# A change to a kernel

A Trainium2 kernel in raw Bass. Each change is traced through the code before it is run; then its result is given, and at the end why.

## The inputs

From the reference program:

~~~python
kernel_name = 'mk_cond_resid_d2_seqx_r2_c74ad0'
~~~

The reference program's inputs, by name, type and shape:

~~~text
x: float32 [16, 512, 512]
itok_B_0_8: int32 [16]
itok_B_0_7: int32 [16]
L0_cond_W1: float32 [10, 512, 128]
L0_cond_b1: float32 [10, 128]
L0_cond_W2: float32 [10, 128, 512]
L0_cond_b2: float32 [10, 512]
L0_cond_gamma: float32 [10, 512]
L0_cond_beta: float32 [10, 512]
L1_cond_W1: float32 [512, 2048]
L1_cond_b1: float32 [2048]
L1_cond_W2: float32 [2048, 384]
L1_cond_b2: float32 [384]
L1_cond_We: float32 [8, 2048, 128]
L1_cond_be: float32 [8, 128]
~~~

## The kernel

This version passes the check below.

~~~python
import numpy as np
import concourse.bass as bass
from concourse import mybir
P = 128
class Batch:
    def __init__(self, reg, offset):
        self.reg, self.offset = reg, offset
    def index(self):
        return self.reg + self.offset
    def count(self, per_batch, extra):
        return self.reg * per_batch + (self.offset * per_batch + extra)
def build(nc, xT, x, lang, expert, a_w1, a_b1, a_w2, a_b2, a_gamma, a_beta,
          m_w1, m_b1, m_w2, m_b2, m_we, m_be, out):
    f32, f32r, i32 = mybir.dt.float32, mybir.dt.float32r, mybir.dt.int32
    ALU, ACT = mybir.AluOpType, mybir.ActivationFunctionType
    EPS = 1e-5
    BATCHES, TOK, D = x.shape
    HID = m_b1.shape[0] * m_b1.shape[1]
    SHARED, PART = m_w2.shape[1], m_we.shape[-1]
    LANGS, EXPERTS = a_w1.shape[0], m_we.shape[0]
    KC = D // P
    TT = TOK // P
    HC = HID // P
    LAG = 2
    PAIRS = HC // 2
    def sb(name, shape, dt=f32):
        return nc.alloc_sbuf_tensor(name, shape, dt)
    w1_hi, w1_lo = (sb(f"w1_{h}", [P, HC, KC, P], f32r) for h in ("hi", "lo"))
    w2_hi, w2_lo = (sb(f"w2_{h}", [P, HC, D], f32r) for h in ("hi", "lo"))
    x1T_hi, x1T_lo = (sb(f"x1T_{h}", [P, KC, TOK], f32r) for h in ("hi", "lo"))
    g_raw = sb("g_raw", [P, 2, TOK])
    g_hi, g_lo = (sb(f"g_{h}", [P, 2, TOK], f32r) for h in ("hi", "lo"))
    x1 = sb("x1", [P, TT, D])
    resid = sb("resid", [P, TT, D])
    expert_raw = sb("expert_raw", [P, 2, 2, PART])
    m_bias = sb("m_bias", [P, D])
    m_b1_sb = sb("m_b1_sb", [P, HC])
    xT_raw = sb("xT_raw", [P, 2, TOK])
    xT_hi, xT_lo = (sb(f"xT_{h}", [P, 2, TOK], f32r) for h in ("hi", "lo"))
    x_sb = sb("x_sb", [P, TT, D])
    u = sb("u", [P, 2, D])
    a_w_raw = sb("a_w_raw", [P, 2, D])
    aw1_hi, aw1_lo = (sb(f"aw1_{h}", [P, KC, P], f32r) for h in ("hi", "lo"))
    aw2_hi, aw2_lo = (sb(f"aw2_{h}", [P, D], f32r) for h in ("hi", "lo"))
    h0_raw = xT_raw[:, 0, :]
    h0_hi, h0_lo = (sb(f"h0_{h}", [P, TOK], f32r) for h in ("hi", "lo"))
    b2_bc, gamma_bc, beta_bc = (sb(n, [P, D]) for n in ("b2_bc", "gamma_bc", "beta_bc"))
    a_b1_sb = sb("a_b1_sb", [P, 1])
    stats = sb("stats", [P, 6])
    mean_var = sb("mean_var", [P, 2, 2])
    var_eps = sb("var_eps", [P, 2])
    rstd = sb("rstd", [P, 2])
    spare = sb("spare", [P, 1])
    ones = sb("ones", [P, 1, 1])
    minus_half = sb("minus_half", [P, 1])
    ident = sb("ident", [P, P])
    w_raw = resid
    up = [nc.alloc_psum_tensor(f"up{n}", [P, TOK], f32) for n in range(2)]
    down = [nc.alloc_psum_tensor(f"down{t}", [P, D], f32) for t in range(TT)]
    aux = [nc.alloc_psum_tensor(f"aux{n}", [P, TOK], f32) for n in range(2)]
    def sem(name):
        return nc.alloc_semaphore(name)
    in_xT = [sem(f"in_xT{n}") for n in range(2)]
    in_x = [sem(f"in_x{t}") for t in range(TT)]
    in_aw = [sem(f"in_aw{n}") for n in range(2)]
    in_vec, in_b1, in_mb, in_const = sem("in_vec"), sem("in_b1"), sem("in_mb"), sem("in_const")
    in_e = [sem(f"in_e{n}") for n in range(2)]
    in_w = [sem(f"in_w{n}") for n in range(4)]
    out_done = [sem(f"out_done{t}") for t in range(TT)]
    pe_up, pe_down, pe_y = sem("pe_up"), sem("pe_down"), sem("pe_y")
    pe_a1, pe_a2, pe_tr = sem("pe_a1"), sem("pe_a2"), sem("pe_tr")
    act_g, act_ghi, act_xhi = sem("act_g"), sem("act_ghi"), sem("act_xhi")
    act_h0, act_h0hi, act_x1hi = sem("act_h0"), sem("act_h0hi"), sem("act_x1hi")
    dve_glo, dve_xlo, dve_h0lo, dve_x1lo = sem("dve_glo"), sem("dve_xlo"), sem("dve_h0lo"), sem("dve_x1lo")
    dve_u, dve_st, dve_mv, dve_var, dve_nrm, dve_out = (
        sem(n) for n in ("dve_u", "dve_st", "dve_mv", "dve_var", "dve_nrm", "dve_out"))
    pool_c, pool_ident, pool_aw, pool_awh = sem("pool_c"), sem("pool_ident"), sem("pool_aw"), sem("pool_awh")
    pool_xb, pool_rstd, pool_gm, pool_x1, pool_res = (
        sem(n) for n in ("pool_xb", "pool_rstd", "pool_gm", "pool_x1", "pool_res"))
    pool_eh, pool_e, pool_wh, pool_w = sem("pool_eh"), sem("pool_e"), sem("pool_wh"), sem("pool_w")
    def raw(ap):
        return ap.bitcast(f32)
    def three_passes(eng, bank, a_hi, a_lo, b_hi, b_lo, first, last):
        eng.matmul(bank, a_hi, b_hi, start=first, stop=False)
        eng.matmul(bank, a_hi, b_lo, start=False, stop=False)
        return eng.matmul(bank, a_lo, b_hi, start=False, stop=last)
    def pe_up_step(eng, i, j):
        if j >= 2:
            eng.wait_ge(act_g, i.count(HC, j - 1))
        eng.wait_ge(pool_w, 2 * j + 1)
        for k in range(KC):
            if j == 0:
                eng.wait_ge(dve_x1lo, i.count(KC, k + 1))
            last = three_passes(eng, up[j % 2][:, :], w1_hi[:, j, k, :], w1_lo[:, j, k, :],
                                x1T_hi[:, k, :], x1T_lo[:, k, :], k == 0, k == KC - 1)
        last.then_inc(pe_up, 1)
    def pe_down_step(eng, i, j):
        if j == 0:
            eng.wait_ge(dve_out, i.count(TT, 0))
        eng.wait_ge(pool_w, 2 * j + 2)
        if j % 2 == 0:
            eng.wait_ge(pool_e, i.count(PAIRS, j // 2 + 1))
        eng.wait_ge(dve_glo, i.count(HC, j + 1))
        for t in range(TT):
            s = slice(t * P, (t + 1) * P)
            last = three_passes(eng, down[t][:, :], g_hi[:, j % 2, s], g_lo[:, j % 2, s],
                                w2_hi[:, j, :], w2_lo[:, j, :], j == 0, j == HC - 1)
            if j == HC - 1:
                last.then_inc(pe_y, 1)
            elif t == TT - 1:
                last.then_inc(pe_down, 1)
    def pe_adapter_up(eng, m, k):
        if k == 0:
            eng.wait_ge(pool_aw, m.count(2, 1))
        eng.wait_ge(dve_xlo, m.count(KC, k + 1))
        three_passes(eng, aux[0][:, :], aw1_hi[:, k, :], aw1_lo[:, k, :], xT_hi[:, k % 2, :],
                     xT_lo[:, k % 2, :], k == 0, k == KC - 1).then_inc(pe_a1, 1)
    def pe_adapter_down(eng, m, t):
        if t == 0:
            eng.wait_ge(pool_aw, m.count(2, 2))
            eng.wait_ge(dve_h0lo, m.count(1, 1))
        if t >= 2:
            eng.wait_ge(dve_u, m.count(TT, t - 1))
        s = slice(t * P, (t + 1) * P)
        three_passes(eng, aux[(t + 1) % 2][:, :], h0_hi[:, s], h0_lo[:, s],
                     aw2_hi[:, :], aw2_lo[:, :], True, True).then_inc(pe_a2, 1)
    def pe_transpose(eng, m, c):
        if c == 0:
            eng.wait_ge(pool_x1, m.count(TT, TT))
        if c >= 2:
            eng.wait_ge(dve_x1lo, m.count(KC, c - 1))
        for t in range(TT):
            last = eng.transpose(aux[(c + 1) % 2][:, t * P:(t + 1) * P],
                                 x1[:, t, c * P:(c + 1) * P], ident[:, :])
        last.then_inc(pe_tr, 1)
    def act_gelu(eng, i, j):
        eng.wait_ge(pe_up, i.count(HC, j + 1))
        eng.wait_ge(dve_glo, i.count(HC, max(j - 1, 0)))
        eng.activation(g_raw[:, j % 2, :], up[j % 2][:, :], ACT.Gelu,
                       bias=m_b1_sb[:, j:j + 1]).then_inc(act_g, 1)
    def act_gelu_hi(eng, i, j):
        eng.wait_ge(act_g, i.count(HC, j + 1))
        if j >= 2:
            eng.wait_ge(pe_down, i.count(HC - 1, j - 1))
        else:
            eng.wait_ge(pe_y, i.count(TT, 0))
        eng.copy(g_hi[:, j % 2, :], g_raw[:, j % 2, :]).then_inc(act_ghi, 1)
    def act_xT_hi(eng, m, k):
        eng.wait_ge(in_xT[k % 2], m.count(16 * KC // 2, 16 * (k // 2 + 1)))
        eng.wait_ge(pe_a1, m.count(KC, max(k - 1, 0)))
        eng.copy(xT_hi[:, k % 2, :], xT_raw[:, k % 2, :]).then_inc(act_xhi, 1)
    def act_relu(eng, m):
        eng.wait_ge(pe_a1, m.count(KC, KC))
        eng.wait_ge(dve_xlo, m.count(KC, KC))
        eng.wait_ge(in_b1, m.count(16, 16))
        eng.activation(h0_raw, aux[0][:, :], ACT.Relu, bias=a_b1_sb[:, 0:1]).then_inc(act_h0, 1)
        eng.wait_ge(act_h0, m.count(1, 1))
        eng.wait_ge(pe_a2, m.count(TT, 0))
        eng.copy(h0_hi[:, :], h0_raw).then_inc(act_h0hi, 1)
    def act_x1T_hi(eng, m, c):
        eng.wait_ge(pe_tr, m.count(KC, c + 1))
        eng.wait_ge(pe_up, m.count(HC, 0))
        eng.copy(x1T_hi[:, c, :], aux[(c + 1) % 2][:, :]).then_inc(act_x1hi, 1)
    def dve_gelu_lo(eng, i, j):
        eng.wait_ge(act_ghi, i.count(HC, j + 1))
        eng.tensor_tensor(g_lo[:, j % 2, :], g_raw[:, j % 2, :], raw(g_hi[:, j % 2, :]),
                          ALU.subtract).then_inc(dve_glo, 1)
    def dve_xT_lo(eng, m, k):
        eng.wait_ge(act_xhi, m.count(KC, k + 1))
        eng.tensor_tensor(xT_lo[:, k % 2, :], xT_raw[:, k % 2, :], raw(xT_hi[:, k % 2, :]),
                          ALU.subtract).then_inc(dve_xlo, 1)
    def dve_relu_lo(eng, m):
        eng.wait_ge(act_h0hi, m.count(1, 1))
        eng.tensor_tensor(h0_lo[:, :], h0_raw, raw(h0_hi[:, :]), ALU.subtract).then_inc(dve_h0lo, 1)
    def dve_x1T_lo(eng, m, c):
        eng.wait_ge(act_x1hi, m.count(KC, c + 1))
        eng.tensor_tensor(x1T_lo[:, c, :], aux[(c + 1) % 2][:, :], raw(x1T_hi[:, c, :]),
                          ALU.subtract).then_inc(dve_x1lo, 1)
    def dve_moments(eng, m, t):
        s = t % 2
        eng.wait_ge(pe_a2, m.count(TT, t + 1))
        eng.wait_ge(pool_xb, m.count(2 * TT, 2 * t + 1))
        eng.tensor_tensor(u[:, s, :], aux[(t + 1) % 2][:, :], u[:, s, :], ALU.add).then_inc(dve_u, 1)
        eng.wait_ge(dve_u, m.count(TT, t + 1))
        eng.bn_stats(stats[:, :], u[:, s, :]).then_inc(dve_st, 1)
        eng.wait_ge(dve_st, m.count(TT, t + 1))
        eng.memset(spare[:, :], 0.0)
        eng.bn_aggr(mean_var[:, s, :], stats[:, :]).then_inc(dve_mv, 1)
        eng.wait_ge(dve_mv, m.count(TT, t + 1))
        eng.tensor_scalar(var_eps[:, s:s + 1], mean_var[:, s, 1:2], EPS, None, ALU.add).then_inc(dve_var, 1)
    def dve_normalise(eng, m, t):
        s = t % 2
        eng.wait_ge(pool_rstd, m.count(TT, t + 1))
        eng.tensor_scalar(u[:, s, :], u[:, s, :], mean_var[:, s, 0:1], rstd[:, s:s + 1],
                          ALU.subtract, ALU.mult).then_inc(dve_nrm, 1)
    def dve_output(eng, i, t):
        eng.wait_ge(pe_y, i.count(TT, t + 1))
        eng.wait_ge(pool_res, i.count(TT, t + 1))
        eng.tensor_tensor(resid[:, t, :], down[t][:, :], resid[:, t, :], ALU.add).then_inc(dve_out, 1)
    def pool_adapter_weights(eng, m, n):
        hi, lo = ((aw1_hi[:, :, :].rearrange("p k n -> p (k n)"), aw1_lo[:, :, :].rearrange("p k n -> p (k n)"))
                  if n == 0 else (aw2_hi[:, :], aw2_lo[:, :]))
        eng.wait_ge(in_aw[n], m.count(16, 16))
        eng.wait_ge(pe_a1 if n == 0 else pe_a2, m.count(KC if n == 0 else TT, 0))
        eng.tensor_tensor(hi, a_w_raw[:, n, :], ones[:, 0, :].to_broadcast([P, D]), ALU.mult).then_inc(pool_awh, 1)
        eng.wait_ge(pool_awh, m.count(2, n + 1))
        eng.tensor_tensor(lo, a_w_raw[:, n, :], raw(hi), ALU.subtract).then_inc(pool_aw, 1)
    def pool_bias(eng, m, t):
        s = t % 2
        eng.wait_ge(in_x[t], m.count(16, 16))
        if t == 0:
            eng.wait_ge(in_vec, m.count(48, 48))
        eng.wait_ge(pool_x1, m.count(TT, max(t - 1, 0)))
        eng.tensor_tensor(u[:, s, :], x_sb[:, t, :], b2_bc[:, :], ALU.add).then_inc(pool_xb, 1)
        eng.wait_ge(pool_xb, m.count(2 * TT, 2 * t + 1))
        eng.tensor_tensor(x_sb[:, t, :], x_sb[:, t, :], beta_bc[:, :], ALU.add).then_inc(pool_xb, 1)
    def pool_rsqrt(eng, m, t):
        s = t % 2
        eng.wait_ge(dve_var, m.count(TT, t + 1))
        eng.wait_ge(dve_nrm, m.count(TT, max(t - 1, 0)))
        eng.tensor_tensor(rstd[:, s:s + 1], var_eps[:, s:s + 1], minus_half[:, :], ALU.pow).then_inc(pool_rstd, 1)
    def pool_finish(eng, m, t, has_last):
        s = t % 2
        eng.wait_ge(dve_nrm, m.count(TT, t + 1))
        eng.tensor_tensor(u[:, s, :], u[:, s, :], gamma_bc[:, :], ALU.mult).then_inc(pool_gm, 1)
        eng.wait_ge(pool_gm, m.count(TT, t + 1))
        eng.wait_ge(pool_xb, m.count(2 * TT, 2 * t + 2))
        if has_last:
            eng.wait_ge(pool_res, m.count(TT, 0))
        eng.wait_ge(pe_tr, m.count(KC, 0))
        eng.tensor_tensor(x1[:, t, :], u[:, s, :], x_sb[:, t, :], ALU.add).then_inc(pool_x1, 1)
    def pool_residual(eng, i, t):
        eng.wait_ge(pool_x1, i.count(TT, TT))
        eng.wait_ge(in_mb, i.count(16, 32))
        eng.wait_ge(out_done[t], i.count(16, 0))
        eng.tensor_tensor(resid[:, t, :], x1[:, t, :], m_bias[:, :], ALU.add).then_inc(pool_res, 1)
    def pool_expert(eng, m, p, has_last):
        js, cols = slice(2 * p, 2 * p + 2), slice(SHARED, D)
        eng.wait_ge(in_e[p % 2], m.count(16 * PAIRS // 2, 16 * (p // 2 + 1)))
        if has_last:
            last = Batch(m.reg, m.offset - 1)
            if p < PAIRS - 1:
                eng.wait_ge(pe_down, last.count(HC - 1, 2 * p + 2))
            else:
                eng.wait_ge(pe_y, last.count(TT, TT))
        eng.tensor_tensor(w2_hi[:, js, cols], expert_raw[:, p % 2, :, :], ones[:, :, :].to_broadcast([P, 2, PART]), ALU.mult).then_inc(pool_eh, 1)
        eng.wait_ge(pool_eh, m.count(PAIRS, p + 1))
        eng.tensor_tensor(w2_lo[:, js, cols], expert_raw[:, p % 2, :, :], raw(w2_hi[:, js, cols]),
                          ALU.subtract).then_inc(pool_e, 1)
    def pool_weights(eng, j, n):
        slot = (2 * j + n) % 4
        if n == 0:
            src = w_raw[:, slot, :]
            hi, lo = (w[:, j, :, :].rearrange("p k n -> p (k n)") for w in (w1_hi, w1_lo))
        else:
            src = w_raw[:, slot, 0:SHARED]
            hi, lo = (w[:, j, 0:SHARED] for w in (w2_hi, w2_lo))
        eng.wait_ge(in_w[slot], 16 * ((2 * j + n) // 4 + 1))
        eng.tensor_copy(hi, src).then_inc(pool_wh, 1)
        eng.wait_ge(pool_wh, 2 * j + n + 1)
        eng.tensor_tensor(lo, src, raw(hi), ALU.subtract).then_inc(pool_w, 1)
    def load_xT(eng, m, k):
        if k < 2:
            eng.wait_ge(dve_xlo, m.count(KC, 0))
            if k == 0:
                eng.wait_ge(dve_h0lo, m.count(1, 0))
        else:
            eng.wait_ge(dve_xlo, m.count(KC, k - 1))
        eng.dma_start(xT_raw[:, k % 2, :], xT[m.index(), k, :, :]).then_inc(in_xT[k % 2], 16)
    def load_layer0(eng, m, language):
        eng.wait_ge(pool_aw, m.count(2, 0))
        eng.dma_start(a_w_raw[:, 0, :], a_w1[language, :, :]).then_inc(in_aw[0], 16)
        eng.dma_start(a_w_raw[:, 1, :], a_w2[language, :, :]).then_inc(in_aw[1], 16)
        eng.wait_ge(act_h0, m.count(1, 0))
        eng.dma_start(a_b1_sb[:, :], a_b1[language, :, :]).then_inc(in_b1, 16)
        eng.wait_ge(pool_x1, m.count(TT, 0))
        for dst, src in ((b2_bc, a_b2), (gamma_bc, a_gamma), (beta_bc, a_beta)):
            eng.dma_start(dst[:, :], src[language, :, :].to_broadcast([P, D])).then_inc(in_vec, 16)
        for t in range(TT):
            eng.dma_start(x_sb[:, t, :], x[m.index(), t * P:(t + 1) * P, :]).then_inc(in_x[t], 16)
    def load_expert(eng, m, expert_id, p):
        eng.wait_ge(pool_e, m.count(PAIRS, max(p - 1, 0)))
        eng.dma_start(expert_raw[:, p % 2, :, :], m_we[expert_id, p, :, :, :]).then_inc(in_e[p % 2], 16)
    def load_expert_bias(eng, m, expert_id):
        eng.wait_ge(pool_res, m.count(TT, 0))
        eng.dma_start(m_bias[:, SHARED:D], m_be[expert_id, :, :].to_broadcast([P, PART])).then_inc(in_mb, 16)
    def store(eng, i, t):
        eng.wait_ge(dve_out, i.count(TT, t + 1))
        eng.dma_start(out[i.index(), t * P:(t + 1) * P, :], resid[:, t, :]).then_inc(out_done[t], 16)
    def ids(eng, m):
        language = eng.value_load(lang[0:1, bass.ds(m.index(), 1)], min_val=0, max_val=LANGS - 1)
        expert_id = eng.value_load(expert[0:1, bass.ds(m.index(), 1)], min_val=0, max_val=EXPERTS - 1)
        return language, expert_id
    XT, A1, RELU, A2, LN = 1, 2, 6, 7, 8
    def pe_iteration(eng, i, m):
        for j in range(HC):
            pe_up_step(eng, i, j)
            if m:
                if A1 <= j < A1 + KC:
                    pe_adapter_up(eng, m, j - A1)
                if A2 <= j < A2 + TT:
                    pe_adapter_down(eng, m, j - A2)
                if j >= HC - 2:
                    pe_transpose(eng, m, j - (HC - 2))
            if j >= LAG:
                pe_down_step(eng, i, j - LAG)
        pe_down_step_order = range(HC - LAG, HC)
        for j in pe_down_step_order:
            if m and j == HC - LAG:
                pe_transpose(eng, m, 2)
            if m and j == HC - LAG + 1:
                pe_transpose(eng, m, 3)
            pe_down_step(eng, i, j)
    def act_iteration(eng, i, m):
        for j in range(HC):
            act_gelu(eng, i, j)
            if m and XT <= j < XT + KC:
                act_xT_hi(eng, m, j - XT)
            if m and j == RELU:
                act_relu(eng, m)
            act_gelu_hi(eng, i, j)
        if m:
            for c in range(KC):
                act_x1T_hi(eng, m, c)
    def dve_iteration(eng, i, m):
        for j in range(HC):
            if m:
                if XT <= j < XT + KC:
                    dve_xT_lo(eng, m, j - XT)
                if j == RELU:
                    dve_relu_lo(eng, m)
                if LN < j <= LN + TT:
                    dve_normalise(eng, m, j - LN - 1)
                if LN <= j < LN + TT:
                    dve_moments(eng, m, j - LN)
            dve_gelu_lo(eng, i, j)
        if m:
            for c in range(KC):
                dve_x1T_lo(eng, m, c)
        for t in range(TT):
            dve_output(eng, i, t)
    def pool_iteration(eng, i, m):
        for t in range(TT):
            pool_residual(eng, i, t)
        if not m:
            return
        for j in range(HC):
            if j < 2:
                pool_adapter_weights(eng, m, j)
            if j in (2, 3):
                pool_bias(eng, m, j - 2)
            if LN < j <= LN + TT:
                t = j - LN - 1
                pool_finish(eng, m, t, True)
                if t + 2 < TT:
                    pool_bias(eng, m, t + 2)
            if LN <= j < LN + TT:
                pool_rsqrt(eng, m, j - LN)
            if j >= 4 and j % 2 == 0:
                pool_expert(eng, m, (j - 4) // 2, True)
        for p in range((HC - 4) // 2, PAIRS):
            pool_expert(eng, m, p, True)
    def sp_iteration(eng, i, m):
        if m:
            language, expert_id = ids(eng, m)
            load_xT(eng, m, 0)
            load_xT(eng, m, 1)
            load_layer0(eng, m, language)
            load_expert(eng, m, expert_id, 0)
            load_expert(eng, m, expert_id, 1)
            load_expert_bias(eng, m, expert_id)
            load_xT(eng, m, 2)
            load_xT(eng, m, 3)
            for p in range(2, PAIRS):
                load_expert(eng, m, expert_id, p)
        for t in range(TT):
            store(eng, i, t)
    def run(eng, iteration):
        with eng.Fori(0, BATCHES - 1) as reg:
            iteration(eng, Batch(reg, 0), Batch(reg, 1))
        iteration(eng, Batch(0, BATCHES - 1), None)
    first = Batch(0, 0)
    block_ctx = nc.Block()
    with block_ctx as block:
        @block.sync
        def _(eng):
            language, expert_id = ids(eng, first)
            load_xT(eng, first, 0)
            load_xT(eng, first, 1)
            load_layer0(eng, first, language)
            load_xT(eng, first, 2)
            load_xT(eng, first, 3)
            for j in range(HC):
                for n in range(2):
                    v = 2 * j + n
                    if v >= 4:
                        eng.wait_ge(pool_w, v - 3)
                    if n == 0:
                        eng.dma_start(w_raw[:, v % 4, :], m_w1[j, :, :]).then_inc(in_w[v % 4], 16)
                    else:
                        eng.dma_start(w_raw[:, v % 4, 0:SHARED], m_w2[j * P:(j + 1) * P, :]).then_inc(in_w[v % 4], 16)
                if j % 2 == 0:
                    load_expert(eng, first, expert_id, j // 2)
                if j == 0:
                    eng.dma_start(m_b1_sb[:, :], m_b1).then_inc(in_const, 16)
                    eng.dma_start(m_bias[:, 0:SHARED], m_b2.to_broadcast([P, SHARED])).then_inc(in_mb, 16)
                    load_expert_bias(eng, first, expert_id)
            run(eng, sp_iteration)
            for t in range(TT):
                eng.wait_ge(out_done[t], 16 * BATCHES)
        @block.tensor
        def _(eng):
            for k in range(KC):
                pe_adapter_up(eng, first, k)
            for t in range(TT):
                pe_adapter_down(eng, first, t)
            eng.wait_ge(pool_ident, 1)
            for c in range(KC):
                pe_transpose(eng, first, c)
            run(eng, pe_iteration)
        @block.scalar
        def _(eng):
            for k in range(KC):
                act_xT_hi(eng, first, k)
            act_relu(eng, first)
            for c in range(KC):
                act_x1T_hi(eng, first, c)
            eng.wait_ge(in_const, 16)
            run(eng, act_iteration)
        @block.vector
        def _(eng):
            for k in range(KC):
                dve_xT_lo(eng, first, k)
            dve_relu_lo(eng, first)
            for t in range(TT + 1):
                if t > 0:
                    dve_normalise(eng, first, t - 1)
                if t < TT:
                    dve_moments(eng, first, t)
            for c in range(KC):
                dve_x1T_lo(eng, first, c)
            run(eng, dve_iteration)
        @block.gpsimd
        def _(eng):
            eng.memset(minus_half[:, :], -0.5).then_inc(pool_c, 1)
            eng.memset(ident[:, :], 0.0).then_inc(pool_c, 1)
            eng.memset(ones[:, :, :], 1.0).then_inc(pool_c, 1)
            eng.wait_ge(pool_c, 3)
            eng.affine_select(out=ident[:, :], in_=ident[:, :], compare_op=ALU.not_equal, fill=1.0,
                              base=0, pattern=[[-1, P]], channel_multiplier=1).then_inc(pool_ident, 1)
            pool_adapter_weights(eng, first, 0)
            pool_adapter_weights(eng, first, 1)
            pool_bias(eng, first, 0)
            pool_bias(eng, first, 1)
            for t in range(TT + 1):
                if t > 0:
                    pool_finish(eng, first, t - 1, False)
                    if t + 1 < TT:
                        pool_bias(eng, first, t + 1)
                if t < TT:
                    pool_rsqrt(eng, first, t)
            for j in range(HC):
                pool_weights(eng, j, 0)
                pool_weights(eng, j, 1)
                if j % 2 == 0:
                    pool_expert(eng, first, j // 2, False)
            eng.wait_ge(pool_w, 2 * HC)
            run(eng, pool_iteration)
def kernel(x, itok_B_0_8, itok_B_0_7, L0_cond_W1, L0_cond_b1, L0_cond_W2, L0_cond_b2,
           L0_cond_gamma, L0_cond_beta, L1_cond_W1, L1_cond_b1, L1_cond_W2, L1_cond_b2,
           L1_cond_We, L1_cond_be):
    import concourse.bacc as bacc
    from concourse.bass_utils import run_bass_kernel_spmd
    B, S, D = x.shape
    L, _, A = L0_cond_W1.shape
    HID = L1_cond_W1.shape[1]
    E, _, PART = L1_cond_We.shape
    KC, HC = D // P, HID // P
    c = np.ascontiguousarray
    arrays = {
        "xT": c(np.asarray(x).transpose(0, 2, 1).reshape(B, KC, P, S)),
        "x": c(x),
        "lang": c(np.asarray(itok_B_0_8).reshape(1, B)),
        "expert": c(np.asarray(itok_B_0_7).reshape(1, B)),
        "a_w1": c(np.asarray(L0_cond_W1).reshape(L, KC, P, A).transpose(0, 2, 1, 3).reshape(L, P, KC * A)),
        "a_b1": c(np.asarray(L0_cond_b1).reshape(L, A, 1)),
        "a_w2": c(L0_cond_W2),
        "a_b2": c(np.asarray(L0_cond_b2).reshape(L, 1, D)),
        "a_gamma": c(np.asarray(L0_cond_gamma).reshape(L, 1, D)),
        "a_beta": c(np.asarray(L0_cond_beta).reshape(L, 1, D)),
        "m_w1": c(np.asarray(L1_cond_W1).reshape(KC, P, HC, P).transpose(2, 1, 0, 3).reshape(HC, P, KC * P)),
        "m_b1": c(np.asarray(L1_cond_b1).reshape(HC, P).T),
        "m_w2": c(L1_cond_W2),
        "m_b2": c(np.asarray(L1_cond_b2).reshape(1, D - PART)),
        "m_we": c(np.asarray(L1_cond_We).reshape(E, HC // 2, 2, P, PART).transpose(0, 1, 3, 2, 4)),
        "m_be": c(np.asarray(L1_cond_be).reshape(E, 1, PART)),
    }
    nc = bacc.Bacc("TRN2", target_bir_lowering=False, num_devices=1, dynamic_dma_scratch_size=256)
    args = [nc.dram_tensor(n, a.shape, mybir.dt.from_np(a.dtype), kind="ExternalInput").ap()
            for n, a in arrays.items()]
    out = nc.dram_tensor("out", (B, S, D), mybir.dt.float32, kind="ExternalOutput").ap()
    build(nc, *args, out)
    return run_bass_kernel_spmd(nc, [arrays], core_ids=[0]).results[0]["out"]
~~~

## The check

Each version is built for the chip and then run in the instruction-level simulator with its race detector on. The run must end, and the outputs must be finite and agree with the reference within bounds. A version can fail by a data race, a semaphore race, a deadlock, NaN or inf, wrong values, a read of memory that it has not written, or a refusal by the build. The simulator fills memory that was never written with NaN and refuses most reads of bytes that still belong to an earlier tile. The race detector takes semaphore waits and drains, with what follows from them, as order. Queue order serves between TensorE's matmuls and transposes, except in the row-tile case below; on another engine it does not order a compute instruction's write after an earlier compute instruction's read, whatever the distance. It also counts as data races, when nothing orders them, two engines on one PSUM bank and 32-partition quadrant, reads included; two matmuls from different row tiles of one tiling mode into one bank and quadrant; and two Pool instructions in which different Q7 cores both read or both write the same 16 partitions, the cores being counted from each operand's start partition. A wait on an engine's compute instruction covers its earlier compute instructions. Most reads of SBUF or PSUM bytes last written under another tensor's name are refused, padding included.

## Change 1, to the kernel above

~~~diff
--- before.py
+++ after.py
@@ -77,7 +77,8 @@
     pool_c, pool_ident, pool_aw, pool_awh = sem("pool_c"), sem("pool_ident"), sem("pool_aw"), sem("pool_awh")
     pool_xb, pool_rstd, pool_gm, pool_x1, pool_res = (
         sem(n) for n in ("pool_xb", "pool_rstd", "pool_gm", "pool_x1", "pool_res"))
-    pool_eh, pool_e, pool_wh, pool_w = sem("pool_eh"), sem("pool_e"), sem("pool_wh"), sem("pool_w")
+    pool_eh, pool_e = sem("pool_eh"), sem("pool_e")
+    act_whi, dve_w = sem("act_whi"), sem("dve_w")
     def raw(ap):
         return ap.bitcast(f32)
     def three_passes(eng, bank, a_hi, a_lo, b_hi, b_lo, first, last):
@@ -87,7 +88,7 @@
     def pe_up_step(eng, i, j):
         if j >= 2:
             eng.wait_ge(act_g, i.count(HC, j - 1))
-        eng.wait_ge(pool_w, 2 * j + 1)
+        eng.wait_ge(dve_w, 2 * j + 1)
         for k in range(KC):
             if j == 0:
                 eng.wait_ge(dve_x1lo, i.count(KC, k + 1))
@@ -97,7 +98,7 @@
     def pe_down_step(eng, i, j):
         if j == 0:
             eng.wait_ge(dve_out, i.count(TT, 0))
-        eng.wait_ge(pool_w, 2 * j + 2)
+        eng.wait_ge(dve_w, 2 * j + 2)
         if j % 2 == 0:
             eng.wait_ge(pool_e, i.count(PAIRS, j // 2 + 1))
         eng.wait_ge(dve_glo, i.count(HC, j + 1))
@@ -145,6 +146,17 @@
         else:
             eng.wait_ge(pe_y, i.count(TT, 0))
         eng.copy(g_hi[:, j % 2, :], g_raw[:, j % 2, :]).then_inc(act_ghi, 1)
+    def weight_tiles(j, n):
+        slot = (2 * j + n) % 4
+        if n == 0:
+            return (w_raw[:, slot, :],
+                    *(w[:, j, :, :].rearrange("p k n -> p (k n)") for w in (w1_hi, w1_lo)))
+        return (w_raw[:, slot, 0:SHARED], w2_hi[:, j, 0:SHARED], w2_lo[:, j, 0:SHARED])
+    def act_weights_hi(eng, j):
+        for n in range(2):
+            src, hi, _ = weight_tiles(j, n)
+            eng.wait_ge(in_w[(2 * j + n) % 4], 16 * ((2 * j + n) // 4 + 1))
+            eng.copy(hi, src).then_inc(act_whi, 1)
     def act_xT_hi(eng, m, k):
         eng.wait_ge(in_xT[k % 2], m.count(16 * KC // 2, 16 * (k // 2 + 1)))
         eng.wait_ge(pe_a1, m.count(KC, max(k - 1, 0)))
@@ -165,6 +177,11 @@
         eng.wait_ge(act_ghi, i.count(HC, j + 1))
         eng.tensor_tensor(g_lo[:, j % 2, :], g_raw[:, j % 2, :], raw(g_hi[:, j % 2, :]),
                           ALU.subtract).then_inc(dve_glo, 1)
+    def dve_weights_lo(eng, j):
+        for n in range(2):
+            src, hi, lo = weight_tiles(j, n)
+            eng.wait_ge(act_whi, 2 * j + n + 1)
+            eng.tensor_tensor(lo, src, raw(hi), ALU.subtract).then_inc(dve_w, 1)
     def dve_xT_lo(eng, m, k):
         eng.wait_ge(act_xhi, m.count(KC, k + 1))
         eng.tensor_tensor(xT_lo[:, k % 2, :], xT_raw[:, k % 2, :], raw(xT_hi[:, k % 2, :]),
@@ -247,18 +264,6 @@
         eng.wait_ge(pool_eh, m.count(PAIRS, p + 1))
         eng.tensor_tensor(w2_lo[:, js, cols], expert_raw[:, p % 2, :, :], raw(w2_hi[:, js, cols]),
                           ALU.subtract).then_inc(pool_e, 1)
-    def pool_weights(eng, j, n):
-        slot = (2 * j + n) % 4
-        if n == 0:
-            src = w_raw[:, slot, :]
-            hi, lo = (w[:, j, :, :].rearrange("p k n -> p (k n)") for w in (w1_hi, w1_lo))
-        else:
-            src = w_raw[:, slot, 0:SHARED]
-            hi, lo = (w[:, j, 0:SHARED] for w in (w2_hi, w2_lo))
-        eng.wait_ge(in_w[slot], 16 * ((2 * j + n) // 4 + 1))
-        eng.tensor_copy(hi, src).then_inc(pool_wh, 1)
-        eng.wait_ge(pool_wh, 2 * j + n + 1)
-        eng.tensor_tensor(lo, src, raw(hi), ALU.subtract).then_inc(pool_w, 1)
     def load_xT(eng, m, k):
         if k < 2:
             eng.wait_ge(dve_xlo, m.count(KC, 0))
@@ -291,6 +296,10 @@
         language = eng.value_load(lang[0:1, bass.ds(m.index(), 1)], min_val=0, max_val=LANGS - 1)
         expert_id = eng.value_load(expert[0:1, bass.ds(m.index(), 1)], min_val=0, max_val=EXPERTS - 1)
         return language, expert_id
+    first = Batch(0, 0)
+    EARLY = 2
+    def weights_at(j):
+        return [w for w in (EARLY + 2 * j, EARLY + 2 * j + 1) if w < HC]
     XT, A1, RELU, A2, LN = 1, 2, 6, 7, 8
     def pe_iteration(eng, i, m):
         for j in range(HC):
@@ -314,6 +323,9 @@
     def act_iteration(eng, i, m):
         for j in range(HC):
             act_gelu(eng, i, j)
+            if i is first:
+                for w in weights_at(j):
+                    act_weights_hi(eng, w)
             if m and XT <= j < XT + KC:
                 act_xT_hi(eng, m, j - XT)
             if m and j == RELU:
@@ -324,6 +336,9 @@
                 act_x1T_hi(eng, m, c)
     def dve_iteration(eng, i, m):
         for j in range(HC):
+            if i is first:
+                for w in weights_at(j):
+                    dve_weights_lo(eng, w)
             if m:
                 if XT <= j < XT + KC:
                     dve_xT_lo(eng, m, j - XT)
@@ -340,8 +355,9 @@
         for t in range(TT):
             dve_output(eng, i, t)
     def pool_iteration(eng, i, m):
-        for t in range(TT):
-            pool_residual(eng, i, t)
+        if i is not first:
+            for t in range(TT):
+                pool_residual(eng, i, t)
         if not m:
             return
         for j in range(HC):
@@ -349,6 +365,10 @@
                 pool_adapter_weights(eng, m, j)
             if j in (2, 3):
                 pool_bias(eng, m, j - 2)
+            if i is first and j == LN:
+                eng.wait_ge(dve_w, 2 * HC)
+                for t in range(TT):
+                    pool_residual(eng, i, t)
             if LN < j <= LN + TT:
                 t = j - LN - 1
                 pool_finish(eng, m, t, True)
@@ -376,10 +396,10 @@
         for t in range(TT):
             store(eng, i, t)
     def run(eng, iteration):
-        with eng.Fori(0, BATCHES - 1) as reg:
+        iteration(eng, first, Batch(0, 1))
+        with eng.Fori(1, BATCHES - 1) as reg:
             iteration(eng, Batch(reg, 0), Batch(reg, 1))
         iteration(eng, Batch(0, BATCHES - 1), None)
-    first = Batch(0, 0)
     block_ctx = nc.Block()
     with block_ctx as block:
         @block.sync
@@ -394,7 +414,7 @@
                 for n in range(2):
                     v = 2 * j + n
                     if v >= 4:
-                        eng.wait_ge(pool_w, v - 3)
+                        eng.wait_ge(dve_w, v - 3)
                     if n == 0:
                         eng.dma_start(w_raw[:, v % 4, :], m_w1[j, :, :]).then_inc(in_w[v % 4], 16)
                     else:
@@ -423,6 +443,8 @@
             for k in range(KC):
                 act_xT_hi(eng, first, k)
             act_relu(eng, first)
+            for j in range(EARLY):
+                act_weights_hi(eng, j)
             for c in range(KC):
                 act_x1T_hi(eng, first, c)
             eng.wait_ge(in_const, 16)
@@ -437,6 +459,8 @@
                     dve_normalise(eng, first, t - 1)
                 if t < TT:
                     dve_moments(eng, first, t)
+            for j in range(EARLY):
+                dve_weights_lo(eng, j)
             for c in range(KC):
                 dve_x1T_lo(eng, first, c)
             run(eng, dve_iteration)
@@ -459,12 +483,8 @@
                         pool_bias(eng, first, t + 1)
                 if t < TT:
                     pool_rsqrt(eng, first, t)
-            for j in range(HC):
-                pool_weights(eng, j, 0)
-                pool_weights(eng, j, 1)
-                if j % 2 == 0:
-                    pool_expert(eng, first, j // 2, False)
-            eng.wait_ge(pool_w, 2 * HC)
+            for p in range(PAIRS):
+                pool_expert(eng, first, p, False)
             run(eng, pool_iteration)
 def kernel(x, itok_B_0_8, itok_B_0_7, L0_cond_W1, L0_cond_b1, L0_cond_W2, L0_cond_b2,
            L0_cond_gamma, L0_cond_beta, L1_cond_W1, L1_cond_b1, L1_cond_W2, L1_cond_b2,
~~~

### Trace

1. The diff, hunk by hunk.
- Semaphores: `pool_wh` and `pool_w` go; `act_whi` and `dve_w` come.
- `pe_up_step` and `pe_down_step`: waits on `pool_w` become waits on `dve_w`, with the same counts.
- New `weight_tiles`, `act_weights_hi` (ScalarE copy into `w1_hi`/`w2_hi`) and `dve_weights_lo` (VectorE subtract into `w1_lo`/`w2_lo`). `pool_weights` is removed.
- `first` is moved up; `EARLY = 2` and `weights_at(j)` are added.
- `act_iteration` and `dve_iteration`: when `i is first`, each trip j also handles weights 2+2j and 3+2j.
- `pool_iteration`: for `first`, `pool_residual` moves to `j == LN` behind `wait_ge(dve_w, 2 * HC)`.
- `run`: batch 0 is peeled; `Fori` starts at 1.
- SP: the slot-reuse wait becomes `dve_w`.
- ACT and DVE preludes: weights 0 and 1 are added. Pool prelude: only the `pool_expert` calls remain.

2. Sizes. `pe_transpose` is called with c = HC-2 and HC-1 mapped to 0 and 1, then with 2 and 3, so KC = 4 and D = 512. `dve_normalise` runs at LN < j <= LN+TT, with LN = 8. For every t to be normalised within `range(HC)`, HC >= 9+TT, so HC >= 10 for any TT. With TOK = 512 (one bank) TT is 4, so HC >= 13. The argument below needs only HC >= 10.

3. Operand legality. `eng.copy(hi, src)` on ScalarE reads fp32 SBUF and writes f32r SBUF, the same form as the `g_hi` copy. The VectorE subtract has two SBUF inputs, both starting at partition 0, so the cross-quadrant hang of the Trainium skill's VectorE page does not arise. Nothing fails here.

4. Slot reuse of `w_raw`. Is a slot overwritten while it is still read? SP, for load v, does `eng.wait_ge(dve_w, v - 3)`. The previous user of slot v%4 is piece v-4, whose subtract is the (v-3)th increment. That subtract first waited `act_whi >= v-3`, so the ScalarE copy is covered as well. For v=4 the wait is `dve_w >= 1`, which is piece 0. Closed by that wait.

5. `w_raw` aliases `resid`. Does the first residual overwrite unread weights? `pool_residual` for `first` sits behind `eng.wait_ge(dve_w, 2 * HC)`, by which time every piece has been read. Closed.

6. Do ScalarE and Pool both write `w2_hi`? ScalarE writes columns `0:SHARED` and Pool writes `SHARED:D`. They are disjoint. PE waits both `dve_w` at 2j+2 and `pool_e`. Closed.

7. Prelude progress. SP loads batch 0's xT and layer-0 data, then pieces v = 0..3 with no wait, plus expert pair 0, `m_b1` and the biases. ACT does xT, relu, then weights 0 and 1 (pieces 0..3). DVE does its moments and then the subtracts, giving `dve_w` = 4. SP can then issue v = 4..7, since v=7 needs 4. ACT finishes x1T, `in_const` is met, and it enters `act_iteration(first, Batch(0,1))`. Pool expert p=0 needs `in_e[0] >= 16`, which SP supplied at j=0. No stall so far.

8. Iteration 0 on ACT, trip j=0. `act_gelu(0)` waits `pe_up >= 1`; PE up step 0 needs `dve_w >= 1` and `dve_x1lo`, both available. Then `weights_at(0)` = [2, 3], so pieces 4..7 are copied and `act_whi` = 8. `act_gelu_hi(0)` waits `pe_y >= 0`. DVE at j=0 subtracts the same pieces, so `dve_w` = 8. SP may now issue v = 8..11.

9. Trip j=1 on ACT. `act_gelu(1)` waits `pe_up >= 2`; PE step 1 needs `dve_w >= 3`, met. `weights_at(1)` = [4, 5], so pieces 8..11 are copied and `act_whi` = 12. DVE at j=1 does the matching subtracts, so `dve_w` = 12. SP may issue v up to 15, since 15-3 = 12.

10. Still at j=1, `if m and XT <= j < XT + KC: act_xT_hi(eng, m, 0)` runs with m = `Batch(0, 1)`. It waits `in_xT[0]` for `m.count(16 * KC // 2, 16)` = 32 + 16 = 48. Who has incremented `in_xT[0]`? Batch 0's loads k=0 and k=2 give 32. The third increment is `load_xT(eng, m, 0)` in `sp_iteration`, which SP reaches only by `run(eng, sp_iteration)`, after the whole `for j in range(HC)` weight loop.

11. Can SP finish that loop meanwhile? At j=8, v=16, it executes `eng.wait_ge(dve_w, 13)`. `dve_w` is 12. The thirteenth increment is the subtract of piece 12, weight 6, which waits `act_whi >= 13`. Weight 6 belongs to `weights_at(2)` = [6, 7], issued by ACT at j=2, behind the `act_xT_hi` of j=1 in ACT's own queue. So ACT waits for SP's batch-1 xT, SP waits for DVE, and DVE waits for ACT.

12. Does HC or timing break the cycle? The last SP wait is `dve_w >= 2*HC - 4`, at least 16 with HC >= 10, while 12 is the most reachable before the xT wait. With HC = 16 it would be 28. Both of ACT's preceding weight groups are already counted. No other queue issues `load_xT` or increments `in_xT`. DVE at j=1 also stops in `dve_xT_lo` on `act_xhi`, which comes from the same blocked copy. The cycle depends only on queue order and counts, so it holds on every schedule.

13. Did the former code avoid this? There `pool_weights` ran for every j in Pool's prelude, before any engine needed batch-1 data, so SP could leave its weight loop. Moving the work into iteration 0 while SP keeps all weight loads ahead of batch 1's loads makes the dependency circular.

14. Remaining places. Pool's experts need `in_e` from SP. Pair 4, loaded at the end of j=8, is behind the same SP wait, so Pool stops too. PE at j=2 enters `pe_adapter_up(m, 0)`, which waits `pool_aw >= 3` and would need batch-1 `in_aw`; it stops as well. The peeled `Fori(1, BATCHES - 1)` leaves the batch counts consistent: `Batch(reg, 1)` at reg=1 is batch 2, and batch 1's loads belong to the peeled call.

15. Weighing. The slot reuse, the alias with `resid` and the column split are all ordered by the printed waits, and no race was found before the stall. The certain fault is the three-way wait ACT (`in_xT[0] >= 48`), SP (`dve_w >= 13`), DVE (`act_xhi >= 5`). The forecast is that the run stops in the peeled iteration 0, at trip j=1 on ScalarE, as a deadlock.

Verdict before the run: it deadlocks (chance of passing: 2 in 100).

### Result

The version deadlocked.

~~~text
DeadlockException: Deadlock detected!
simulate(): machine quiescent with 25 timeline(s) still parked — deadlock:
  core 0 I-169: parked on SemWait { wait: SyncWait { sync_type: semaphore, id: 156, ant_name: Some("dve_w"), wait_mode: sem_ge_imm, wait_value: Some(13), wait_reg: None }, receive_overhead_ns: 0 }
  core 0 I-2246: parked on SemWait { wait: SyncWait { sync_type: semaphore, id: 100, ant_name: Some("in_xT0"), wait_mode: sem_ge_imm, wait_value: Some(48), wait_reg: None }, receive_overhead_ns: 4 }
  core 0 I-2814: parked on SemWait { wait: SyncWait { sync_type: semaphore, id: 130, ant_name: Some("act_xhi"), wait_mode: sem_ge_imm, wait_value: Some(5), wait_reg: None }, receive_overhead_ns: 7 }
[cut]
~~~

## Trying a fix

Steps 10 to 12 found this fault: I-169 is SP's `dve_w` wait for 13, I-2246 the `in_xT0` wait for 48, I-2814 DVE's `act_xhi` wait for 5. Batch 1's inputs must precede later weights; experts and `load_xT` 2 and 3 hide further cycles.

~~~diff
--- before.py
+++ after.py
@@ -384,12 +384,14 @@
         if m:
             language, expert_id = ids(eng, m)
-            load_xT(eng, m, 0)
-            load_xT(eng, m, 1)
-            load_layer0(eng, m, language)
+            if i is not first:
+                load_xT(eng, m, 0)
+                load_xT(eng, m, 1)
+                load_layer0(eng, m, language)
             load_expert(eng, m, expert_id, 0)
             load_expert(eng, m, expert_id, 1)
             load_expert_bias(eng, m, expert_id)
-            load_xT(eng, m, 2)
-            load_xT(eng, m, 3)
+            if i is not first:
+                load_xT(eng, m, 2)
+                load_xT(eng, m, 3)
             for p in range(2, PAIRS):
                 load_expert(eng, m, expert_id, p)
@@ -420,7 +422,17 @@
                     else:
                         eng.dma_start(w_raw[:, v % 4, 0:SHARED], m_w2[j * P:(j + 1) * P, :]).then_inc(in_w[v % 4], 16)
-                if j % 2 == 0:
-                    load_expert(eng, first, expert_id, j // 2)
+                if j == EARLY - 1:
+                    for p in range(1, PAIRS):
+                        load_expert(eng, first, expert_id, p)
+                    second = Batch(0, 1)
+                    next_language, _ = ids(eng, second)
+                    load_xT(eng, second, 0)
+                    load_xT(eng, second, 1)
+                    load_layer0(eng, second, next_language)
+                if j == EARLY + 5:
+                    load_xT(eng, second, 2)
+                    load_xT(eng, second, 3)
                 if j == 0:
+                    load_expert(eng, first, expert_id, 0)
                     eng.dma_start(m_b1_sb[:, :], m_b1).then_inc(in_const, 16)
                     eng.dma_start(m_bias[:, 0:SHARED], m_b2.to_broadcast([P, SHARED])).then_inc(in_mb, 16)
~~~

Pool finishes batch 0's experts without later weights. Batch 1's first inputs then precede weight 2, and `load_xT` 2 and 3 follow weight 7, when DVE trips 1 and 2 have what they need. SP can reach the last weights and batch 1's expert bias before Pool needs them. The moved calls keep their waits and their totals. The main risks are another cycle in the peeled iteration and the second set of id loads; both look small. Chance of passing: 87 in 100.

The patched version passed the check.

The run confirms that the peeled iteration now finishes, with no race found and right values; the patched version was not run on a chip. The patch cures the fault and keeps the splitting on ScalarE and VectorE. It gives up an overlap: piece 4 is issued only after `pool_e` reaches PAIRS - 2 and batch 1's first loads are issued. Moving the experts and `load_xT` 2 and 3 was not tested alone.

## Why change 1 failed

The rule, from the code, is that each queue issues in order, so a wait is never met if an increment that it needs lies behind a wait that depends on it. Before the change, Pool split every piece in its prelude, waiting on nothing of batch 1, so SP always left its weight loop.

A chip would hang too (not run): the debugging page of the Trainium skill lists unsatisfiable semaphore waits as a cause of hangs.

The trace in hindsight. Steps 10 and 11 decided it, with weight 6 queued on ScalarE behind the blocked copy; step 12's account of VectorE holds as well.

Step 13 gives a wrong reason in one clause: in the former code the splitting was not finished "before any engine needed batch-1 data". ScalarE could reach `act_xT_hi` at j=1 once `pool_w` was 3, while Pool was still splitting. That code was safe because Pool's prelude waits on nothing of batch 1, so `pool_w` kept rising. The limit of 12, the final SP wait of 2*HC - 4 and Pool's stop at pair 4 recount correctly.

Step 2 infers TT = 4 from TOK = 512, but the cycle needs only HC >= 10, as it says. The deadlock left the closings of steps 4 to 6 partly untested. The patched version keeps their waits and passed, which agrees with them.

To carry over. When work moves from a prelude into a loop iteration, list what each queue still issues before that iteration's loads, and check that no producer's earlier waits need work which a consumer does only after waiting for that producer.
